# A change to a kernel

A Trainium2 kernel in raw Bass. Each change is traced through the code before it is run; then its result is given, and at the end why.

## The inputs

From the reference program:

~~~python
kernel_name = 'mk_conv_seq_d2_conv_nchw256_95fe4f'
~~~

The reference program's inputs, by name, type and shape:

~~~text
x: float32 [4, 256, 64, 64]
L0_conv_Wq: float32 [32, 256]
L0_conv_bq: float32 [32]
L0_conv_Wk: float32 [32, 256]
L0_conv_bk: float32 [32]
L0_conv_Wv: float32 [256, 256]
L0_conv_bv: float32 [256]
L0_conv_gamma: float32 [1]
L1_conv_theta_w: float32 [32, 256]
L1_conv_theta_b: float32 [32]
L1_conv_phi_w: float32 [32, 256]
L1_conv_phi_b: float32 [32]
L1_conv_g_w: float32 [128, 256]
L1_conv_g_b: float32 [128]
L1_conv_out_w: float32 [256, 128]
L1_conv_out_b: float32 [256]
L1_conv_gamma: float32 [1]
~~~

## The kernel

This version passes the check below. Parts that the changes do not touch are left out, as marked.

~~~python
from collections import namedtuple
from contextlib import ExitStack
import concourse.bass as bass
from concourse import mybir
B, C, N = 4, 256, 4096
P = 128
DK = C // 8
DV = C // 2
CT = C // P
R3 = 3 * DK
CH = 512
NCH = N // CH
SUBS = CH // P
IMG_W = 64
PW = IMG_W // 2
KT = (N // P, N // 4 // P)
KC = (N // CH, N // 4 // CH)
VT = (CT, 1)
WCOLS = 2 * P + C + DV
W_KQ, W_V, W_G = (0, P), 2 * P, 2 * P + C
COL_KQ, COL_BV, COL_BG, COL_BO, COL_G0, COL_G1 = (0, 1), 2, 4, 5, 7, 8
NCOLS = 9
RING, PRING = 4, 3
SRING = 2
AHEAD, SPLIT_AHEAD, SUM_AHEAD, SOFT = 3, 2, 2, 2
# ... lines 26 to 46 stand in the diff
    return TILE[g]
def chunk_no(l, b, n):
    return POSITION[l, b, n]
def chunk_before(l, b, n):
    i = POSITION[l, b, n]
    return SEQ[i - 1] if i else None
def wide(l, b, n):
    return l == 0 and n < (NCH - 2 if b + 1 < B else NCH - 1) and not (n == 0 and b > 0)
WIDE_NO = {chunk: i for i, chunk in enumerate(c for c in SEQ if wide(*c))}
SECOND_BEFORE = {chunk: sum(c[0] for c in SEQ[:i]) for i, chunk in enumerate(SEQ)}
def output_bank(l, n):
    return l * n % 2
def summed_in_pairs(l, b, n):
    prev = chunk_before(l, b, n)
    return l == 0 and (prev is None or prev[0] == 0)
def own_x1(b, c):
    return not (c == 0 and b > 0)
X_ORDER = [(0, 0, c) for c in range(ASLOTS, NCH)]
for _b in range(1, B):
    X_ORDER += [(0, _b, c) for c in (0, 1, 2, 3, 4, 6, 5, 7)] + [(2, _b, 6), (1, _b, 0)]
X_USE = {use: i for i, use in enumerate(X_ORDER)}
def replaced(l, b, n):
# ... lines 69 to 76 stand in the diff
ROUNDS0 = ((0, 2, (9, 3), (10, 1), (10, 3)), (0, 3, (11, 1), (12, 1), (12, 3)), (0, 4, (15, 3), (16, 1), (16, 3)),
           (0, 6, (18, 3), (19, 1), (20, 1)), (0, 5, (21, 3), (22, 1), (22, 3)), (0, 7, (22, 3), (23, 1), (23, 3)),
           (2, 6, (26, 3), (27, 1), (27, 3)))
KEYS0 = ((0, (2, 1), X1, (3, 1)), (1, (3, 3), X1, (4, 3)), (2, (12, 1), X1, (13, 1)), (3, (14, 1), X1, (15, 1)),
         (4, (18, 1), X1, (19, 1)), (6, (21, 1), X1, (22, 1)), (5, (23, 3), X1, (24, 3)), (7, (25, 3), X1, (26, 3)))
VALUES0 = ((0, 0, (2, 3), X2, (3, 3)), (0, 1, (4, 3), X2, (5, 3)), (1, 0, (6, 3), X2, (7, 3)),
           (1, 1, (8, 3), X2, (9, 3)), (2, 0, (13, 3), X2, (14, 3)), (2, 1, (15, 1), X2, (16, 1)),
           (3, 0, (17, 1), X2, (18, 1)), (3, 1, (18, 3), X2, (19, 3)), (4, 0, (20, 3), X2, (21, 1)),
           (4, 1, (21, 3), X2, (22, 3)), (5, 0, (24, 3), X2, (25, 3)), (5, 1, (26, 1), X2, (27, 1)),
           (6, 0, (28, 3), X2, (29, 3)), (6, 1, (30, 1), X2, (31, 1)))
VALUES0_NEXT = ((7, 0, (1, 1), X2, (2, 1)), (7, 1, (2, 3), X2, (3, 3)))
MAXIMA0 = ((0, ((7, 3, X0), (8, 1, X0), (8, 3, X0), (9, 3, X0))), (1, ((10, 3, X0), (11, 3, X0), (12, 1, X0), (12, 3, X0))),
           (2, ((14, 1, X0), (14, 3, X0), (15, 1, X0), (15, 3, X0))), (3, ((16, 3, X0), (17, 3, X0), (18, 1, X0), (18, 3, X0))),
           (4, ((20, 3, X0), (21, 1, X0), (21, 3, X0), (22, 3, X0))), (6, ((23, 3, X0), (24, 2, X0), (24, 3, X0), (25, 2, X0))),
           (5, ((25, 3, X0), (26, 1, X0), (26, 3, X0), (27, 1, X1))), (7, ((27, 1, X0), (27, 3, X1), (27, 3, X0), (28, 2, X0))))
MAXIMA1 = ((0, 3, X0), (1, 3, X0), (2, 3, X0), (3, 3, X0), (4, 1, X0), (5, 1, X0), (5, 3, X0), (6, 3, X0))
def make_plan():
    before, during, bank = {}, {}, {}
    def on(job, at):
        bank[job] = at
        return job
    def maxima(l, b, n, kc, sub, at):
        return on(Job("ST", l, b, n, kc * SUBS + sub), at)
# ... lines 100 to 104 left out
    def rounding(l, b, c):
        return [Job("X", l, b, c, 0)] + [Job("XL", l, b, c, k) for k in range(CT)]
    def put(g, place, *jobs):
        for job in jobs:
            during.setdefault(g, []).append(Entry(place, job))
# ... lines 110 to 112 left out
    for c in range(NCH):
        k, kl, v0, vl0, v1, vl1 = project0(0, c, [turn[(3 * c + i) % len(turn)] for i in range(3)])
        st = [maxima(0, 0, 0, c - 1, s, st_turn[(4 * c + s) % 3]) for s in range(SUBS)] if c else []
# ... lines 116 to 125 left out
    before[0] = begin
    def second_layer(g, b, c, x, xl, k1, k1k, k1m, g1, t1, t1l):
        put(g + x[0], x[1], Job("X", 1, b, c, 0))
        for k in range(CT):
            put(g + xl[k][0], xl[k][1], Job("XL", 1, b, c, k))
        put(g + k1[0], k1[1], on(Job("K1", 1, b, c, 0), X1))
        put(g + k1k[0], k1k[1], Job("K1K", 1, b, c, 0), Job("K1Q", 1, b, c, 0))
        put(g + k1m[0], k1m[1], Job("K1M", 1, b, c, 0), Job("K1L", 1, b, c, 0))
        put(g + g1[0], g1[1], on(Job("G1", 1, b, c, 0), g1[2]))
        put(g + t1[0], t1[1], on(Job("T1", 1, b, c, 0), t1[2]))
        put(g + t1l[0], t1l[1], Job("T1L", 1, b, c, 0))
        if own_x1(b, c):
            put(g + xl[1][0] + 1, 1, Job("XC", 1, b, c, 0))
# ... lines 139 to 141 left out
        for c, k, _, _, low_at in table:
            put(g + low_at[0], low_at[1], Job("V0L", 0, b, c, k))
        for c, k, at, where, _ in table:
            put(g + at[0], at[1], on(Job("V0", 0, b, c, k), where))
    def place_maxima(g, jobs, slots):
        for (l, b, n, kc, s), (t, place, at) in zip(jobs, slots, strict=True):
# ... lines 148 to 150 left out
    for l, b, n in SEQ:
        g = tile_no(l, b, n)
        prev = chunk_before(l, b, n)
        more = b + 1 < B
        if l == 1:
            continue
        last_of_image = n == NCH - 1
        first_of_later = n == 0 and b > 0
# ... lines 159 to 200 left out
        elif more:
            for r, c, at, *low_at in ROUNDS0:
                put(g + at[0], at[1], Job("X", r, b + 1, c, 0))
                for k in range(CT):
                    put(g + low_at[k][0], low_at[k][1], Job("XL", r, b + 1, c, k))
            second_layer(g, *prev[1:], (5, 1), ((6, 1), (6, 3)), (8, 1), (9, 1), (10, 1), (10, 1, X2), (12, 1, X2), (13, 1))
            for c, _, _, low_at in KEYS0:
                put(g + low_at[0], low_at[1], Job("K0L", 0, b + 1, c, 0))
            values0(g, b + 1, VALUES0)
            for c, at, where, _ in KEYS0:
                put(g + at[0], at[1], on(Job("K0", 0, b + 1, c, 0), where))
            place_maxima(g, of(1, b, 4, 0) + of(1, b, 5, 0), MAXIMA1)
            for c, slots in MAXIMA0:
                place_maxima(g, of(0, b + 1, 0, c), slots)
            put(g + 28, 3, Job("M", 0, b + 1, 0, 0))
        else:
            for i in range(NCH - 1):
# ... lines 218 to 254 stand in the diff
            elif more:
                first = (0, b + 1, 0)
                put(g, 3, on(Job("D2", *first, 0), X0))
                for k in range(CT):
                    put(g + 1 + 5 * k, 1, Job("N", *first, k))
                put(g + 1, 1, Job("M", 0, b + 1, 1, 0))
            put(g + KT[1] - 1, 2, on(Job("D1", 1, b, n, 0), X0))
            if n + 2 < NCH:
                for s, t in enumerate((1, 3, 5, 7)):
                    put(g + t, 3, maxima(1, b, n + 2, 1, s, X2))
    tail = (1, B - 1, NCH - 1)
    end = [on(Job("D2", *tail, 0), X0)]
    end += [on(Job("Z", *tail, k), (X0, X1)[k]) for k in range(CT)] + [Job("ZA", *tail, k) for k in range(CT)]
    for entries in during.values():
        entries.sort(key=lambda e: e.place)
    return before, during, end, bank
BEFORE, DURING, END, BANK = make_plan()
def job_order():
    for g in range(TILES):
        for job in BEFORE.get(g, ()):
            yield job
        for entry in DURING.get(g, ()):
            yield entry.job
    for job in END:
        yield job
# ... lines 280 to 285 stand in the diff
def last_read(job):
    if job.l == 1:
        return Job("G1", 1, job.b, job.c, 0)
    if job.l == 0 and rounded_late(job.b, job.c):
        return Job("K0", 0, job.b, job.c, 0)
    return Job("V0", 0, job.b, job.c, 1)
# ... lines 292 to 294 left out
ROUND, HIGH, KEY_NO, BIAS_NO = {}, {}, {}, {}
X_SLOT, X_READ = [], []
ROW_OF = {}
for _job in job_order():
    if _job in BANK:
        USE[_job] = USES[BANK[_job]]
        USES[BANK[_job]] += 1
# ... lines 302 to 320 left out
for _g, _jobs in BEFORE.items():
    for _job in _jobs:
        if _job in BANK and BANK[_job] >= S0:
            LAST_ON[_g, BANK[_job]] = _job
def build(nc, x_d, w_d, wo_d, cols_d, y_d):
# ... lines 326 to 330 left out
    spill_v = nc.dram_tensor("spill", [B, C, N], f32, kind="Internal").ap().rearrange("b (t p) n -> p (b t) n", p=P)
    ctx = ExitStack()
    with ctx:
        def sb(name, shape, dt=f32):
            return ctx.enter_context(nc.sbuf_tensor(name, shape, dt))
        def pb(name):
            return ctx.enter_context(nc.psum_tensor(name, [P, CH], f32))
        def sem(name):
# ... lines 339 to 348 stand in the diff
        xh = [sb(f"xh{i}", [P, CT, CH], f32r) for i in range(2)]
        xl = [sb(f"xl{i}", [P, CT, CH], f32r) for i in range(2)]
        w_sb = prob[:, :, :].rearrange("p i c -> p (i c)")[:, 0:CT * WCOLS].rearrange("p (t m) -> p t m", t=CT)
        wh = sb("wh", [P, CT, WCOLS], f32r)
        wl = sb("wl", [P, CT, WCOLS], f32r)
        wo = sb("wo", [DV, C])
        cols = sb("cols", [P, NCOLS])
        gbv = sb("gbv", [P, CT])
        cb = sb("cb", [P, CT])
        ident = sb("ident", [P, P])
        ones = sb("ones", [P, 1])
        mx0 = sb("mx0", [P, SUBS, KC[0]])
        mx1 = sb("mx1", [P, NCH, SUBS, KC[1]])
        nm_cols, nm_turned = sb("nm_cols", [P, DK], f32r), sb("nm_turned", [P, DK])
        psums, psums_l = sb("psums", [P, CH], f32r), sb("psums_l", [P, CH], f32r)
        ones_r = sb("ones_r", [P, P], f32r)
        rsum = sb("rsum", [P, SUBS])
        osb = sb("osb", [P, CT, CH])
# ... lines 367 to 372 stand in the diff
        aux = (pb("aux0"), pb("aux1"), o_ps[1], *s_ps, pb("aux2"), o_ps[0], acc)
        w_in, cols_in = sem("w_in"), sem("cols_in")
        xa_in = [sem(f"xa_in{i}") for i in range(ASLOTS)]
        xa_out = [sem(f"xa_out{i}") for i in range(ASLOTS)]
        xp_in = [sem(f"xp_in{i}") for i in range(PSLOTS)]
        pool_setup, dve_setup, act_setup, pe_setup = (
            sem("pool_setup"), sem("dve_setup"), sem("act_setup"), sem("pe_setup"))
        s_full, p_ready, ph_ready, pl_ready = sem("s_full"), sem("p_ready"), sem("ph_ready"), sem("pl_ready")
        av_done, acc_done = sem("av_done"), sem("acc_done")
        full = [sem(f"full{i}") for i in range(len(aux))]
        free = [sem(f"free{i}") for i in range(len(aux))]
        xh_ready, xl_ready, high_ready = sem("xh_ready"), sem("xl_ready"), sem("high_ready")
# ... lines 385 to 390 stand in the diff
        low_sums, inverted = sem("low_sums"), sem("inverted")
        psums_ready, o_act, o_dve = sem("psums_ready"), sem("o_act"), sem("o_dve")
# ... lines 393 to 398 stand in the diff
        def key_chunk(b, c):
            return chunk((c - b) % KSLOTS)
        def key_tile(l, b, t):
            if l:
                return slice(t * P, (t + 1) * P)
            at = (t // SUBS - b) % KSLOTS * CH + t % SUBS * P
            return slice(at, at + P)
        def image0(b, n):
            return b * NCH + n
# ... lines 408 to 416 left out
        def wait(eng, sem_, value):
            if value > 0:
                eng.wait_ge(sem_, value)
        def wait_full(eng, job):
            eng.wait_ge(full[BANK[job]], USE[job] + 1)
        def wait_free(eng, job):
            eng.wait_ge(free[BANK[job]], USE[job] + 1)
        def wait_scaled(eng, l, b, c):
            wait_free(eng, Job("D1" if wide(l, b, c) else "D2", l, b, c, 0))
        KQ_K, KQ_Q, NM = slice(0, 2 * DK), slice(2 * DK, R3), slice(R3, R3 + 2)
        Q_PAD = slice(2 * DK, P)
        K1, LK, LQ = slice(0, DK), slice(2 * DK, R3), slice(DK, 2 * DK)
        block = ctx.enter_context(nc.Block())
        @block.sync
        def _(sp):
            def load_x(i):
# ... lines 433 to 436 left out
                dst, loaded, _ = x_of(l, b, c)
                source = spill_v if l == 1 else x_v
                sp.dma_start(dst[:, :, :], source[:, b * CT:(b + 1) * CT, chunk(c)]).then_inc(loaded, 16)
# ... lines 440 to 446 left out
            def load_a(l, b, n):
                slot, _ = a_slot(l, b, n)
                source = spill_v if l else x_v
                sp.dma_start(xa[slot][:, :, :], source[:, b * CT:(b + 1) * CT, chunk(n)]).then_inc(xa_in[slot], 16)
            def store_a(l, b, n):
                slot, turn = a_slot(l, b, n)
                target = y_v if l else spill_v
                if l:
                    sp.wait_ge(y_ready, image0(b, n) + 1)
                    wait_free(sp, Job("Z", 1, b, n, 1))
                elif own_x1(b, n):
                    sp.wait_ge(bias_ready, BIAS_NO[Job("XC", 1, b, n, 0)] + 1)
                else:
                    sp.wait_ge(x1_ready, CT * image0(b, n) + CT)
                sp.dma_start(target[:, b * CT:(b + 1) * CT, chunk(n)], xa[slot][:, :, :]).then_inc(xa_out[slot], 16)
# ... lines 462 to 467 left out
            def entry(job):
# ... lines 469 to 475 left out
                elif name == "M":
# ... lines 477 to 479 left out
                    for q in range(SUBS):
                        sp.dma_start(row[:, :, q, :], nm_turned[q * DK:q * DK + 2 * SUBS, :]).then_inc(nm_in, 16)
# ... lines 482 to 488 left out
            with nc.allow_non_contiguous_dma(reason="rows of one value per partition"):
                for g in range(TILES):
# ... lines 491 to 493 left out
                    if l == 1 and n == 2 and t == 0 and b + 1 < B:
                        load_x(X_USE[1, b + 1, 0])
                    for job in BEFORE.get(g, ()):
                        entry(job)
                        if job.name == "XC":
                            late.setdefault(g + 2, []).append((0, *job[2:4]))
                    for e in DURING.get(g, ()):
                        entry(e.job)
                        _, l, b, c, k = e.job
                        if e.job.name == "ZA" and k == CT - 1 or e.job.name == "N" and k == CT - 1 and not own_x1(b, c):
                            late.setdefault(g + 2, []).append((l, b, c))
                        elif e.job.name == "XC" and own_x1(b, c):
                            late.setdefault(g + 2, []).append((0, b, c))
                for job in END:
                    entry(job)
            for slot in range(ASLOTS):
# ... lines 510 to 516 stand in the diff
            nc.gpsimd.memset(ones_r[:, :].bitcast(f32), 1.0)
            nc.gpsimd.memset(nm_cols[:, :].bitcast(f32), 0.0)
            pool.wait_ge(pool_setup, 2)
            nc.gpsimd.affine_select(out=ident[:, :], in_=ident[:, :], compare_op=ALU.not_equal, fill=1.0,
                                    base=0, pattern=[[-1, P]], channel_multiplier=1).then_inc(pool_setup, 1)
            def split_prob(h):
# ... lines 523 to 525 left out
                nc.gpsimd.tensor_tensor(out=prob_l[:, i, :], in0=prob[:, i, :], in1=prob_h[:, h % RING, :].bitcast(f32),
                                        op=ALU.subtract).then_inc(pl_ready, 1)
            def entry(job):
                name, l, b, c, k = job
                if name == "XL":
                    r = ROUND[Job("X", l, b, c, 0)]
                    src = x_of(l, b, c)[0]
                    pool.wait_ge(xh_ready, r + 1)
                    nc.gpsimd.tensor_tensor(out=xl[X_SLOT[r]][:, k, :], in0=src[:, k, :],
                                            in1=xh[X_SLOT[r]][:, k, :].bitcast(f32),
                                            op=ALU.subtract).then_inc(xl_ready, 1)
# ... lines 537 to 544 stand in the diff
                    if k == 0:
                        pool.wait_ge(normed, image0(b, c) + 1)
                    else:
                        wait_scaled(pool, 0, b, c)
                    nc.gpsimd.tensor_tensor(out=xa[slot][:, k, :], in0=osb[:, k, :], in1=xa[slot][:, k, :],
                                            op=ALU.add).then_inc(x1_ready, 1)
                elif name == "ZA" and k == 0:
# ... lines 552 to 554 left out
                    nc.gpsimd.tensor_tensor(out=xa[slot][:, k, :], in0=zc[:, k, :], in1=xa[slot][:, k, :],
                                            op=ALU.add).then_inc(y_ready, 1)
# ... lines 557 to 566 left out
        def _(act):
            act.dma_start(w_sb, w_v).then_inc(w_in, 16)
            act.dma_start(wo[:, :], wo_d).then_inc(cols_in, 16)
            act.dma_start(cols[:, :], cols_d).then_inc(cols_in, 16)
            act.wait_ge(cols_in, 32)
            for ct in range(CT):
                nc.scalar.activation(gbv[:, ct:ct + 1], cols[:, COL_BV + ct:COL_BV + ct + 1], ACT.Copy,
                                     scale=cols[:, COL_G0:COL_G0 + 1]).then_inc(act_setup, 1)
            def exps(h):
# ... lines 576 to 579 left out
                nc.scalar.activation(prob[:, h % PRING, :], s_ps[s][:, :], ACT.Exp).then_inc(p_ready, 1)
                wait(act, av_done, h - RING + 1)
                nc.scalar.activation(prob_h[:, i, :], s_ps[s][:, :], ACT.Exp).then_inc(ph_ready, 1)
            def copy_o(l, b, n):
                act.wait_ge(av_done, tile_no(l, b, n, KT[l] - 1) + 1)
                prev = chunk_before(l, b, n)
                if prev is not None:
                    if prev[0] == 0:
                        act.wait_ge(x1_ready, CT * image0(*prev[1:]) + CT)
                    else:
                        wait_scaled(act, *prev)
                nc.scalar.activation(osb[:, 0, :], o_ps[output_bank(l, n)][:, :], ACT.Copy).then_inc(o_act, 1)
            def copy_acc(l, b, n):
# ... lines 593 to 595 left out
                act.wait_ge(acc_done, tile_no(l, b, n, KT[l] - 1) + 1)
# ... lines 597 to 599 left out
                nc.scalar.activation(psums[:, :] if wide(l, b, n) else zc[:, 0, :], acc[:, :],
                                     ACT.Copy).then_inc(psums_ready, 1)
            def biased(l, dst, src, rows):
                return nc.scalar.activation(dst, src, ACT.Identity, bias=cols[rows, COL_KQ[l]:COL_KQ[l] + 1])
            def entry(job):
                name, l, b, c, k = job
                bank = aux[BANK[job]] if job in BANK else None
                if name == "X":
                    r = ROUND[job]
                    src, loaded, count = x_of(l, b, c)
                    if l == 1 and own_x1(b, c):
                        act.wait_ge(x1_ready, CT * image0(b, c) + CT)
# ... lines 612 to 615 left out
                    nc.scalar.activation(xh[X_SLOT[r]][:, :, :], src[:, :, :], ACT.Copy).then_inc(xh_ready, 1)
                elif name == "XB":
                    slot, turn = a_slot(0, b, c)
                    act.wait_ge(xa_in[slot], 16 * (turn + 1))
                    if image0(b, c) < ASLOTS:
                        act.wait_ge(xl_ready, CT * ROUND[Job("X", 0, 0, c, 0)] + CT)
                    for ct in range(CT):
                        nc.scalar.activation(xa[slot][:, ct, :], xa[slot][:, ct, :], ACT.Identity,
                                             bias=gbv[:, ct:ct + 1]).then_inc(xb_ready, 1)
                elif name in ("K0", "K1Q"):
                    q = queries[:, q_slot(l, b, c), :]
                    if l:
                        job = Job("K1", 1, b, c, 0)
                        bank = aux[BANK[job]]
                    wait_full(act, job)
# ... lines 631 to 655 stand in the diff
                        act.wait_ge(xl_ready, CT * ROUND[Job("X", 1, b, c, 0)] + CT)
                    else:
                        slot, turn = a_slot(1, b, c)
                        act.wait_ge(xa_in[slot], 16 * (turn + 1))
                    nc.scalar.activation(xa[slot][:, 1, :], xa[slot][:, 1, :], ACT.Identity,
                                         bias=cb[:, 1:2]).then_inc(bias_ready, 1)
                elif name == "Z" and k == 0:
                    j = image0(b, c)
# ... lines 664 to 666 left out
                    nc.scalar.activation(zc[:, k, :], bank[:, :], ACT.Identity, bias=cb[:, k:k + 1],
                                         scale=cols[:, COL_G1:COL_G1 + 1]).then_inc(free[BANK[job]], 1)
            act.wait_ge(act_setup, 2)
            for g in range(TILES):
                l, b, n, t = tile_at(g)
                if t == 0 and g:
                    copy_o(*chunk_before(l, b, n))
# ... lines 674 to 677 left out
                if t == KT[l] - SUM_AHEAD:
                    copy_acc(l, b, n)
                for h in begun_at(g, AHEAD):
                    exps(h)
                for e in DURING.get(g, ()):
                    entry(e.job)
            copy_o(1, B - 1, NCH - 1)
            for job in END:
# ... lines 686 to 692 stand in the diff
            nc.vector.tensor_tensor(out=wl[:, :, :], in0=w_sb, in1=wh[:, :, :].bitcast(f32),
                                    op=ALU.subtract).then_inc(dve_setup, 1)
            dve.wait_ge(cols_in, 32)
            dve.wait_ge(pe_setup, 1)
            nc.vector.tensor_tensor(out=cb[:, :], in0=cols[:, COL_BO:COL_BO + CT], in1=aux[X0][:, 0:CT],
                                    op=ALU.add).then_inc(dve_setup, 1)
            dve.wait_ge(dve_setup, 3)
            nc.vector.tensor_scalar(cb[:, :], cb[:, :], cols[:, COL_G1:COL_G1 + 1], None,
                                    ALU.mult).then_inc(dve_setup, 1)
            def add_prob(h):
# ... lines 703 to 714 left out
                elif t == 1 and summed_in_pairs(l, b, n):
                    nc.vector.tensor_tensor(out=acc[:, :], in0=prob[:, (h - 1) % PRING, :], in1=prob[:, i, :],
                                            op=ALU.add).then_inc(acc_done, 2)
                else:
                    dve.wait_ge(acc_done, h)
                    nc.vector.tensor_tensor(out=acc[:, :], in0=prob[:, i, :], in1=acc[:, :],
                                            op=ALU.add).then_inc(acc_done, 1)
            def copy_o(b, n):
                dve.wait_ge(av_done, tile_no(0, b, n, KT[0] - 1) + 1)
                prev = chunk_before(0, b, n)
                if prev is not None:
                    if prev[0] == 0:
                        dve.wait_ge(x1_ready, CT * image0(*prev[1:]) + CT)
                    else:
                        wait_full(dve, Job("Z", *prev, CT - 1))
                nc.vector.tensor_copy(osb[:, 1, :], o_ps[1][:, :]).then_inc(o_dve, 1)
            def low(dst, src, scalar, hi):
                if scalar is None:
                    return nc.vector.tensor_tensor(out=dst, in0=src, in1=hi.bitcast(f32), op=ALU.subtract)
                return nc.vector.scalar_tensor_tensor(out=dst, in0=src, scalar=scalar, in1=hi.bitcast(f32),
                                                      op0=ALU.add, op1=ALU.subtract)
# ... lines 736 to 744 left out
            def maximum(job):
                _, l, b, n, k = job
                bank = aux[BANK[job]]
                kc, sub = divmod(k, SUBS)
                dst = mx1[:, n, sub, kc:kc + 1] if l else mx0[:, sub, kc:kc + 1]
                wait_full(dve, job)
                ins = nc.vector.tensor_reduce(out=dst, in_=bank[:, :], axis=AX.X, op=ALU.max)
                if LAST_MAX[l, b, n] != job:
                    ins.then_inc(free[BANK[job]], 1)
# ... lines 754 to 761 left out
                nc.vector.tensor_tensor(out=lo, in0=nm, in1=hi.bitcast(f32), op=ALU.subtract).then_inc(free[BANK[job]], 1)
                dve.wait_ge(free[BANK[job]], USE[job] + 1)
                wait(dve, nm_in, 16 * SUBS * ROW_OF[rows])
                nc.vector.transpose(out=nm_turned[:, :], in_=nm_cols[:, :].bitcast(f32)).then_inc(nm_turn, 1)
            def entry(job):
                name, l, b, c, k = job
                bank = aux[BANK[job]] if job in BANK else None
                if name == "ST":
                    maximum(job)
                elif name == "PL":
                    dve.wait_ge(psums_ready, chunk_no(l, b, c) + 1)
                    nc.vector.tensor_tensor(out=psums_l[:, :], in0=acc[:, :], in1=psums[:, :].bitcast(f32),
                                            op=ALU.subtract).then_inc(low_sums, 1)
                elif name == "D1" and not wide(l, b, c):
                    wait_full(dve, job)
                    nc.vector.reciprocal(rsum[:, :], bank[:, 0:SUBS]).then_inc(free[BANK[job]], 1)
                elif name == "R":
                    sums = Job("D1", l, b, c, 0)
                    bank = aux[BANK[sums]]
                    wait_full(dve, sums)
                    at = slice(k * P, (k + 1) * P)
                    nc.vector.reciprocal(bank[:, at], bank[:, at]).then_inc(inverted, 1)
                elif name == "D2":
# ... lines 785 to 787 left out
                    else:
                        sums = Job("D1", l, b, c, 0)
                        dve.wait_ge(inverted, SUBS * (WIDE_NO[l, b, c] + 1))
# ... lines 791 to 793 left out
                    if l == 0:
                        for ct in range(CT):
                            if ct == 1:
                                dve.wait_ge(o_dve, image0(b, c) + 1)
# ... lines 798 to 801 left out
                    else:
                        if prev[0] == 0:
                            dve.wait_ge(x1_ready, CT * image0(*prev[1:]) + CT)
# ... lines 805 to 808 left out
                elif name == "ZA" and k == 1:
                    slot, turn = a_slot(1, b, c)
                    dve.wait_ge(xa_in[slot], 16 * (turn + 1))
                    if not own_x1(b, c):
                        dve.wait_ge(bias_ready, BIAS_NO[Job("XC", 1, b, c, 0)] + 1)
                    product = Job("Z", 1, b, c, 1)
                    wait_full(dve, product)
                    nc.vector.scalar_tensor_tensor(
                        out=xa[slot][:, 1, :], in0=aux[BANK[product]][:, :], scalar=cols[:, COL_G1:COL_G1 + 1],
                        in1=xa[slot][:, 1, :], op0=ALU.mult, op1=ALU.add).then_inc(free[BANK[product]], 1)
                elif name == "G1":
                    wait_full(dve, job)
                    prev = image0(b, c) - 1
                    if prev >= 0:
                        wait_full(dve, Job("T1", 1, prev // NCH, prev % NCH, 0))
                    pool_max(gpool[:, :], bank[:, :]).then_inc(free[BANK[job]], 1)
                elif name == "K1":
                    wait_full(dve, job)
                    prev = image0(b, c) - 1
                    if prev >= 0:
# ... lines 829 to 840 stand in the diff
                    q = queries[:, q_slot(l, b, c), :]
# ... lines 842 to 848 stand in the diff
                    low(q[LQ, :], bank[KQ_Q, :], cols[KQ_Q, COL_KQ[l]:COL_KQ[l] + 1],
                        q[KQ_Q, :]).then_inc(free[BANK[src_job]], 1)
                elif name == "V0L" and not raw(b, k):
# ... lines 852 to 864 stand in the diff
                if t == 0 and prev is not None and prev[0] == 0:
                    copy_o(*prev[1:])
                for job in BEFORE.get(g, ()):
                    entry(job)
                entries_first = t == KT[l] - SUM_AHEAD or l == 0 and n == NCH - 1 and b + 1 < B
# ... lines 870 to 880 left out
        def _(pe):
            mm = nc.tensor.matmul
            pe.wait_ge(cols_in, 32)
            for ct in range(CT):
                last = mm(aux[X0][:, ct:ct + 1], wo[:, ct * P:(ct + 1) * P], cols[:, COL_BG:COL_BG + 1],
                          start=True, stop=True)
            last.then_inc(pe_setup, 1)
            pe.wait_ge(dve_setup, 2)
            pe.wait_ge(pool_setup, 3)
            def scores(h):
                l, b, n, t = tile_at(h)
                if t == 0:
                    pe.wait_ge(nm_in, 16 * SUBS * (ROW_OF[Job("M", l, b, n, 0)] + 1))
# ... lines 894 to 903 stand in the diff
                    if t == 0:
# ... lines 905 to 914 stand in the diff
                            pe.wait_ge(o_dve, image0(*((b + 1, 0) if b + 1 < B else (b, NCH - 1))) + 1)
                        if (h, O0) in LAST_ON:
                            wait_free(pe, LAST_ON[h, O0])
                    if n == 0:
                        wait_free(pe, Job("T1", 1, b, t, 0) if l else Job("V0", 0, b, t // SUBS, t % SUBS // 2))
                        if l == 0 and raw(b, t % SUBS // 2):
                            pe.wait_ge(raw_low, t // SUBS + 1)
                    pe.wait_ge(ph_ready, h + 1)
                elif t == 0 and chunk_before(l, b, n) is not None and chunk_before(l, b, n)[0] == 1:
# ... lines 924 to 934 stand in the diff
                first = True
                pe.wait_ge(xh_ready, r + 1)
                for kt in range(CT):
                    for w in (wh, wl):
                        mm(dst, w[:, kt, w0:w0 + width], xh[X_SLOT[r]][:, kt, :], start=first, stop=False)
                        first = False
                for kt in range(CT):
                    pe.wait_ge(xl_ready, CT * r + kt + 1)
                    last = mm(dst, wh[:, kt, w0:w0 + width], xl[X_SLOT[r]][:, kt, :], start=False, stop=kt == CT - 1)
                return last
            def entry(job):
                if job not in BANK:
                    return
                name, l, b, c, k = job
                at, dst = BANK[job], aux[BANK[job]]
                wait(pe, free[at], USE[job])
                if at == O0 and b > 0:
                    pe.wait_ge(o_act, chunk_no(0, b, NCH - 1) + 1)
                if name == "ST":
# ... lines 954 to 964 stand in the diff
                        mm(dst[:, :], ones_r[:, :], psums[:, :], start=True, stop=False)
                        pe.wait_ge(low_sums, WIDE_NO[l, b, c] + 1)
                        last = mm(dst[:, :], ones_r[:, :], psums_l[:, :], start=False, stop=True)
                    for s in range(0 if wide(l, b, c) else SUBS):
                        last = mm(dst[:, s:s + 1], zc[:, 0, s * P:(s + 1) * P], ones[:, 0:1], start=True, stop=True)
                elif name == "D2":
                    wait_free(pe, Job("D1", l, b, c, 0))
                    for s in range(SUBS):
                        last = mm(dst[:, s * P:(s + 1) * P], rsum[:, s:s + 1].broadcast_to([P, P]), ident[:, :],
                                  start=True, stop=True)
                elif name == "Z":
                    wait_scaled(pe, l, b, c)
                    last = mm(dst[:, :], wo[:, k * P:(k + 1) * P], osb[:, 1, :], start=True, stop=True)
                elif name in ("K0", "K1"):
                    last = conv(dst[:, :], W_KQ[l], P, ROUND[Job("X", l, b, c, 0)])
                elif name == "G1":
                    last = conv(dst[:, :], W_G, DV, ROUND[Job("X", 1, b, c, 0)])
                elif name == "T1":
                    wait_free(pe, Job("G1", 1, b, c, 0))
                    last = nc.tensor.transpose(dst[:, 0:P], gpool[:, :], ident[:, :])
                elif name == "V0":
                    r = ROUND[Job("X", 2 if rounded_late(b, c) else 0, b, c, 0)]
                    pe.wait_ge(xl_ready, CT * r + CT)
                    for i in range(2):
                        pos = slice((2 * k + i) * P, (2 * k + i + 1) * P)
                        part = dst[:, i * C:(i + 1) * C]
# ... lines 991 to 995 left out
                        for kt in range(CT):
                            last = mm(part, xl[X_SLOT[r]][:, kt, pos], wh[:, kt, W_V:W_V + C], start=False,
                                      stop=kt == CT - 1)
                last.then_inc(full[at], 1)
# ... lines 1000 to 1023 left out
def kernel(x, L0_conv_Wq, L0_conv_bq, L0_conv_Wk, L0_conv_bk, L0_conv_Wv, L0_conv_bv, L0_conv_gamma,
# ... lines 1025 to 1036 left out
    cols = np.zeros((P, NCOLS), np.float32)
# ... lines 1038 to 1057 left out
~~~

## The check

Each version is built for the chip and then run in the instruction-level simulator with its race detector on. The run must end, and the outputs must be finite and agree with the reference within bounds. A version can fail by a data race, a semaphore race, a deadlock, NaN or inf, wrong values, a read of memory that it has not written, or a refusal by the build. The simulator fills memory that was never written with NaN and refuses most reads of bytes that still belong to an earlier tile.

## Change 1, to the kernel above

~~~diff
--- before.py
+++ after.py
@@ -26,21 +26,24 @@
 QSLOTS, KSLOTS = 16, KC[0] + 1
 ASLOTS, PSLOTS = 3, 2
 X0, X1, Y, S0, S1, X2, O0, A = range(8)
+HELD = 2
+KSLOTS_SPARE = (NCH - (B - 1)) % KSLOTS
 Job = namedtuple("Job", "name l b c k")
 Entry = namedtuple("Entry", "place job")
 def sequence():
     order = [(0, 0, n) for n in range(NCH)]
     for b in range(B - 1):
         order.append((0, b + 1, 0))
-        order += [(1, b, n) for n in range(NCH)]
+        held = HELD if b + 2 == B else 0
+        order += [(1, b, n) for n in range(NCH - held)]
         order += [(0, b + 1, n) for n in range(1, NCH)]
+        order += [(1, b, n) for n in range(NCH - held, NCH)]
     return order + [(1, B - 1, n) for n in range(NCH)]
 SEQ = sequence()
 TILE = [(*chunk, t) for chunk in SEQ for t in range(KT[chunk[0]])]
 TILES = len(TILE)
 START = {tile[:3]: g for g, tile in enumerate(TILE) if tile[3] == 0}
 POSITION = {chunk: i for i, chunk in enumerate(SEQ)}
-GATE = START[1, B - 1, 0]
 def tile_no(l, b, n, t=0):
     return START[l, b, n] + t
 def tile_at(g):
@@ -69,8 +72,6 @@
     return l == 0 and n == 0 and b > 0
 def begin_step(h, ahead):
     l, b, n, t = tile_at(h)
-    if h >= GATE:
-        return max(h - ahead, GATE)
     return max(h - ahead, START[l, b, n] - SOFT if replaced(l, b, n) else 0)
 def begun_at(g, ahead):
     return [h for h in range(g, min(g + ahead + 1, TILES)) if begin_step(h, ahead) == g]
@@ -218,37 +219,40 @@
                 place_maxima(g, of(1, b, i, 0), [(t, 3, X0) for t in range(i * SUBS, (i + 1) * SUBS)])
         if wide(0, b, n):
             put(g + KT[0] - SUM_AHEAD, 3, Job("PL", 0, b, n, 0))
-        if (more or not last_of_image) and not first_of_later:
+        if last_of_image and not more:
+            second_layer(g + KT[0], b, n, (2, 3), ((3, 1), (3, 3)), (5, 1), (6, 1), (7, 1), (6, 1, X2), (8, 1, X2), (9, 1))
+        if n == 1 and not more:
+            put(g + 2, 1, Job("KO", 1, b, 0, 0))
+        if not first_of_later:
             put(g + KT[0], 1, on(Job("D1", 0, b, n, 0), X1))
         else:
             put(g + KT[0] - 1, 2, on(Job("D1", 0, b, n, 0), X1))
-    b, c = B - 1, NCH - 1
-    last = (0, b, c)
-    d2 = on(Job("D2", *last, 0), X0)
-    k1, g1 = on(Job("K1", 1, b, c, 0), X0), on(Job("G1", 1, b, c, 0), S0)
-    t1 = on(Job("T1", 1, b, c, 0), S0)
-    st = [maxima(1, b, 0, 1, s, (X1, O0, S1, X2)[s]) for s in range(SUBS)]
-    add = [Job("N", *last, k) for k in range(CT)]
-    rnd = rounding(1, b, c)
-    k1k, k1q, k1m, k1l = (Job(name, 1, b, c, 0) for name in ("K1K", "K1Q", "K1M", "K1L"))
-    t1l = Job("T1L", 1, b, c, 0)
-    st_next = [maxima(1, b, 1, 1, s, (X0, O0, X1, X2)[s]) for s in range(SUBS)]
-    before[GATE] = [d2, *add, *rnd, k1, k1k, g1, k1m, t1, *st, Job("M", 1, b, 0, 0), Job("XC", 1, b, c, 0), k1q, k1l,
-                    t1l, *st_next, Job("M", 1, b, 1, 0)]
     for b in range(B):
         more = b + 1 < B
         for n in range(NCH):
             g = tile_no(1, b, n)
             if n == 0 and not own_x1(b, 0):
                 put(g + 4, 1, Job("XC", 1, b, 0, 0))
-            if n:
-                prev = (1, b, n - 1)
+            prev = chunk_before(1, b, n)
+            if prev[0]:
                 put(g, 3, on(Job("D2", *prev, 0), X0))
                 for k in range(CT):
                     put(g + 2 + k, 3, on(Job("Z", *prev, k), (X0, X1)[k]))
                     put(g + 3 + 2 * k, 3, Job("ZA", *prev, k))
+            if n:
                 if n + 1 < NCH:
                     put(g, 1, Job("M", 1, b, n + 1, 0))
+                if prev[0] == 0:
+                    put(g, 3, on(Job("D2", *prev, 0), X0))
+                    for k in range(CT):
+                        put(g + 1, 1 + 2 * k, Job("N", *prev, k))
+                elif b + 2 == B and n == NCH - 1:
+                    for s, (t, place, at) in enumerate(((0, 1, X1), (1, 1, X1), (1, 3, X2), (2, 1, X1))):
+                        put(g + t, place, maxima(1, b + 1, 0, 1, s, at))
+                    put(g + 2, 3, Job("M", 1, b + 1, 0, 0))
+                    for s in range(SUBS):
+                        put(g + 2 + s, 3, maxima(1, b + 1, 1, 1, s, X2))
+                    put(g + 6, 1, Job("M", 1, b + 1, 1, 0))
                 if n in (4, 5) and not more:
                     for i in range(2):
                         put(g + 1 + i, 1, maxima(1, b, NCH - 1, 0, 2 * (n - 4) + i, X1))
@@ -280,6 +284,8 @@
 def x_slot(job):
     if job.l == 2:
         return 1
+    if job.l == 1 and job.b == B - 1:
+        return 0
     return (0, 1, 1, 0, 1, 1, 0, 0)[job.c] if job.l == 0 and job.b else job.c % 2
 def rounded_late(b, c):
     return b > 0 and c == NCH - 2
@@ -339,10 +345,10 @@
             return ctx.enter_context(nc.semaphore(name))
         xa = [sb(f"xa{i}", [P, CT, CH]) for i in range(ASLOTS)]
         xp = [sb(f"xp{i}", [P, CT, CH]) for i in range(PSLOTS)]
-        keys = (sb("keys0", [P, KSLOTS * CH], f32r), sb("keys1", [P, KT[1] * P], f32r))
+        keys0, keys1 = (sb("keys0", [P, KSLOTS * CH], f32r), sb("keys1", [P, KT[1] * P], f32r))
         queries = sb("queries", [P, QSLOTS, CH], f32r)
-        vh = (sb("vh0", [P, KT[0], C], f32r), sb("vh1", [P, KT[1], DV], f32r))
-        vl = (sb("vl0", [P, KT[0], C], f32r), sb("vl1", [P, KT[1], DV], f32r))
+        vh0, vh1 = sb("vh0", [P, KT[0], C], f32r), sb("vh1", [P, KT[1], DV], f32r)
+        vl0, vl1 = sb("vl0", [P, KT[0], C], f32r), sb("vl1", [P, KT[1], DV], f32r)
         prob = sb("prob", [P, PRING, CH])
         prob_h = sb("prob_h", [P, RING, CH], f32r)
         prob_l = sb("prob_l", [P, PRING, CH], f32r)
@@ -367,6 +373,18 @@
         zc = sb("zc", [P, CT, CH])
         gpool = sb("gpool", [P, P])
         ppool = sb("ppool", [2 * DK, P])
+        def in_tiles(tile):
+            return tile[:, :, :].rearrange("p t (u m) -> p (t u) m", m=DV)
+        vh_end, vl_end = in_tiles(xh[1]), in_tiles(xl[1])
+        keys_end = keys0[:, KSLOTS_SPARE * CH:(KSLOTS_SPARE + 1) * CH], wh[:, :, W_V:W_V + 2 * P]
+        def key1_tile(b, t):
+            if b + 1 < B:
+                return keys1[:, t * P:(t + 1) * P]
+            if t < SUBS:
+                return keys_end[0][:, t * P:(t + 1) * P]
+            return keys_end[1][:, t % SUBS // 2, t % 2 * P:(t % 2 + 1) * P]
+        def values(l, b):
+            return (vh0, vl0) if l == 0 else (vh1, vl1) if b + 1 < B else (vh_end, vl_end)
         s_ps = [pb(f"s_ps{i}") for i in range(SRING)]
         o_ps = [pb(f"o_ps{i}") for i in range(2)]
         acc = pb("acc")
@@ -385,6 +403,7 @@
         xb_ready, x1_ready, y_ready = sem("xb_ready"), sem("x1_ready"), sem("y_ready")
         raw_low = sem("raw_low")
         ppool_ready, key1_ready = sem("ppool_ready"), sem("key1_ready")
+        ones_again = sem("ones_again")
         key_high, bias_ready = sem("key_high"), sem("bias_ready")
         mx_chain, rsum_ready, normed = sem("mx_chain"), sem("rsum_ready"), sem("normed")
         nm_turn, nm_in = sem("nm_turn"), sem("nm_in")
@@ -393,6 +412,8 @@
         def chunk(n):
             return slice(n * CH, (n + 1) * CH)
         def q_slot(l, b, n):
+            if l and b == B - 1 and n == NCH - HELD:
+                return n
             if n == NCH - 1:
                 return n if b % 2 == 0 else QSLOTS - 1
             return l * NCH + n
@@ -510,7 +531,7 @@
                 sp.wait_ge(xa_out[slot], 16 * len(SEQ[slot::ASLOTS]))
         @block.gpsimd
         def _(pool):
-            nc.gpsimd.memset(keys[0][R3:P, :].bitcast(f32), 1.0).then_inc(pool_setup, 1)
+            nc.gpsimd.memset(keys0[R3:P, :].bitcast(f32), 1.0).then_inc(pool_setup, 1)
             pool.wait_ge(pool_setup, 1)
             nc.gpsimd.memset(ident[:, :], 0.0).then_inc(pool_setup, 1)
             nc.gpsimd.memset(ones[:, :], 1.0)
@@ -537,8 +558,8 @@
                 elif name == "V0L" and raw(b, k):
                     at = c * SUBS + 2 * k
                     wait_free(pool, Job("V0", 0, b, c, k))
-                    nc.gpsimd.tensor_tensor(out=vl[0][:, at:at + 2, :], in0=zc[:, c % 2, :].rearrange("p (t m) -> p t m", t=2),
-                                            in1=vh[0][:, at:at + 2, :].bitcast(f32), op=ALU.subtract).then_inc(raw_low, 1)
+                    nc.gpsimd.tensor_tensor(out=vl0[:, at:at + 2, :], in0=zc[:, c % 2, :].rearrange("p (t m) -> p t m", t=2),
+                                            in1=vh0[:, at:at + 2, :].bitcast(f32), op=ALU.subtract).then_inc(raw_low, 1)
                 elif name == "N":
                     slot, _ = a_slot(0, b, c)
                     pool.wait_ge(xb_ready, CT * image0(b, c) + CT)
@@ -631,25 +652,25 @@
                     if l == 0:
                         if b and c:
                             act.wait_ge(s_full, tile_no(0, b - 1, NCH - 1, SUBS * c - 1) + 1)
-                        biased(0, keys[0][KQ_K, key_chunk(b, c)], bank[KQ_K, :], KQ_K).then_inc(key_high, 1)
+                        biased(0, keys0[KQ_K, key_chunk(b, c)], bank[KQ_K, :], KQ_K).then_inc(key_high, 1)
                     biased(l, q[Q_PAD, :], bank[Q_PAD, :], Q_PAD)
                     biased(l, q[0:DK, :], bank[KQ_Q, :], KQ_Q).then_inc(high_ready, 1)
                 elif name == "K1K":
                     act.wait_ge(ppool_ready, image0(b, c) + 1)
-                    biased(1, keys[1][KQ_K, c * P:(c + 1) * P], ppool[:, :], KQ_K).then_inc(high_ready, 1)
+                    biased(1, key1_tile(b, c)[KQ_K, :], ppool[:, :], KQ_K).then_inc(high_ready, 1)
                 elif name == "V0":
                     wait_full(act, job)
                     at = c * SUBS + 2 * k
                     if b:
                         act.wait_ge(av_done, tile_no(0, b - 1, NCH - 1, at + 1) + 1)
-                    nc.scalar.activation(vh[0][:, at:at + 2, :], bank[:, :].rearrange("p (t m) -> p t m", t=2),
+                    nc.scalar.activation(vh0[:, at:at + 2, :], bank[:, :].rearrange("p (t m) -> p t m", t=2),
                                          ACT.Copy).then_inc(high_ready, 1)
                     if raw(b, k):
                         wait(act, raw_low, c - 1)
                         nc.scalar.activation(zc[:, c % 2, :], bank[:, :], ACT.Copy).then_inc(free[BANK[job]], 1)
                 elif name == "T1":
                     wait_full(act, job)
-                    nc.scalar.activation(vh[1][:, c, :], bank[:, 0:P], ACT.Copy).then_inc(high_ready, 1)
+                    nc.scalar.activation(values(1, b)[0][:, c, :], bank[:, 0:P], ACT.Copy).then_inc(high_ready, 1)
                 elif name == "XC":
                     if own_x1(b, c):
                         slot, _ = a_slot(0, b, c)
@@ -686,7 +707,7 @@
                 entry(job)
         @block.vector
         def _(dve):
-            nc.vector.memset(keys[1][R3:P, :].bitcast(f32), 1.0)
+            nc.vector.memset(keys1[R3:P, :].bitcast(f32), 1.0)
             dve.wait_ge(w_in, 16)
             nc.vector.tensor_copy(wh[:, :, :], w_sb).then_inc(dve_setup, 1)
             dve.wait_ge(dve_setup, 1)
@@ -829,12 +850,15 @@
                         dve.wait_ge(high_ready, HIGH[Job("K1K", 1, prev // NCH, prev % NCH, 0)] + 1)
                         dve.wait_ge(key1_ready, prev + 1)
                     pool_max(ppool[:, :], bank[KQ_K, :]).then_inc(ppool_ready, 1)
+                elif name == "KO":
+                    wait_full(dve, Job("V0", 0, b, NCH - 1, 1))
+                    nc.vector.memset(keys_end[1][R3:P, :, :].bitcast(f32), 1.0).then_inc(ones_again, 1)
                 elif name == "K1M":
                     at = slice(c * P, (c + 1) * P)
                     dve.wait_ge(high_ready, HIGH[Job("K1K", 1, b, c, 0)] + 1)
                     dve.wait_ge(ppool_ready, image0(b, c) + 1)
-                    low(keys[1][LK, at], ppool[K1, :], cols[K1, COL_KQ[1]:COL_KQ[1] + 1],
-                        keys[1][K1, at]).then_inc(key1_ready, 1)
+                    low(key1_tile(b, c)[LK, :], ppool[K1, :], cols[K1, COL_KQ[1]:COL_KQ[1] + 1],
+                        key1_tile(b, c)[K1, :]).then_inc(key1_ready, 1)
                 elif name in ("K0L", "K1L"):
                     src_job = Job(name[:2], l, b, c, 0)
                     bank = aux[BANK[src_job]]
@@ -842,7 +866,7 @@
                     if l == 0:
                         dve.wait_ge(key_high, KEY_NO[src_job] + 1)
                         at = key_chunk(b, c)
-                        low(keys[0][LK, at], bank[K1, :], cols[K1, COL_KQ[0]:COL_KQ[0] + 1], keys[0][K1, at])
+                        low(keys0[LK, at], bank[K1, :], cols[K1, COL_KQ[0]:COL_KQ[0] + 1], keys0[K1, at])
                         dve.wait_ge(high_ready, HIGH[src_job] + 1)
                     else:
                         dve.wait_ge(high_ready, HIGH[Job("K1Q", 1, b, c, 0)] + 1)
@@ -852,13 +876,14 @@
                     src_job = Job("V0", 0, b, c, k)
                     at = c * SUBS + 2 * k
                     dve.wait_ge(high_ready, HIGH[src_job] + 1)
-                    low(vl[0][:, at:at + 2, :], aux[BANK[src_job]][:, :].rearrange("p (t m) -> p t m", t=2), None,
-                        vh[0][:, at:at + 2, :]).then_inc(free[BANK[src_job]], 1)
+                    low(vl0[:, at:at + 2, :], aux[BANK[src_job]][:, :].rearrange("p (t m) -> p t m", t=2), None,
+                        vh0[:, at:at + 2, :]).then_inc(free[BANK[src_job]], 1)
                 elif name == "T1L":
                     src_job = Job("T1", 1, b, c, 0)
                     dve.wait_ge(high_ready, HIGH[src_job] + 1)
-                    low(vl[1][:, c, :], aux[BANK[src_job]][:, 0:P], None,
-                        vh[1][:, c, :]).then_inc(free[BANK[src_job]], 1)
+                    high_part, low_part = values(1, b)
+                    low(low_part[:, c, :], aux[BANK[src_job]][:, 0:P], None,
+                        high_part[:, c, :]).then_inc(free[BANK[src_job]], 1)
             for g in range(TILES):
                 l, b, n, t = tile_at(g)
                 prev = chunk_before(l, b, n)
@@ -894,10 +919,10 @@
                 wait(pe, ph_ready, h - SRING + 1)
                 if (begin_step(h, AHEAD), S0 + h % SRING) in LAST_ON:
                     wait_free(pe, LAST_ON[begin_step(h, AHEAD), S0 + h % SRING])
-                mm(s_ps[h % SRING][:, :], keys[l][:, key_tile(l, b, t)], queries[:, q_slot(l, b, n), :],
+                mm(s_ps[h % SRING][:, :], key1_tile(b, t) if l else keys0[:, key_tile(l, b, t)], queries[:, q_slot(l, b, n), :],
                    start=True, stop=True).then_inc(s_full, 1)
-            def value(parts, l, t, ct):
-                return parts[l][:, t, ct * P:(ct + 1) * P]
+            def value(part, l, b, t, ct):
+                return values(l, b)[part][:, t, ct * P:(ct + 1) * P]
             def attend(h, ct):
                 l, b, n, t = tile_at(h)
                 if ct == 0:
@@ -905,10 +930,12 @@
                         prev = chunk_before(l, b, n)
                         if prev is None:
                             wait_free(pe, LAST_ON_Y[b])
-                        elif l == 0 or n == 0:
+                        elif l == 0 or n == 0 or prev[0] == 0:
                             pe.wait_ge(o_act, chunk_no(l, b, n) - prev[0])
-                        elif n > 1:
+                        elif n > 1 or b + 1 == B:
                             pe.wait_ge(o_act, chunk_no(l, b, n) - 1)
+                        if l == 1 and b + 2 == B and n == NCH - 1:
+                            pe.wait_ge(o_dve, image0(b + 1, NCH - 1) + 1)
                         if l == 0 and prev is not None and prev[0] == 0:
                             pe.wait_ge(o_dve, image0(*prev[1:]) + 1)
                         if l == 1 and n == 1:
@@ -924,11 +951,11 @@
                     pe.wait_ge(o_act, chunk_no(l, b, n))
                 i, low_at = h % RING, h % PRING
                 out = o_ps[ct if l == 0 else output_bank(l, n)]
-                mm(out[:, :], value(vh, l, t, ct), prob_h[:, i, :], start=t == 0, stop=False)
+                mm(out[:, :], value(0, l, b, t, ct), prob_h[:, i, :], start=t == 0, stop=False)
                 if ct == 0:
                     pe.wait_ge(pl_ready, h + 1)
-                mm(out[:, :], value(vh, l, t, ct), prob_l[:, low_at, :], start=False, stop=False)
-                last = mm(out[:, :], value(vl, l, t, ct), prob_h[:, i, :], start=False, stop=t == KT[l] - 1)
+                mm(out[:, :], value(0, l, b, t, ct), prob_l[:, low_at, :], start=False, stop=False)
+                last = mm(out[:, :], value(1, l, b, t, ct), prob_h[:, i, :], start=False, stop=t == KT[l] - 1)
                 if ct == VT[l] - 1:
                     last.then_inc(av_done, 1)
             def conv(dst, w0, width, r):
@@ -954,11 +981,19 @@
                     kc, sub = divmod(k, SUBS)
                     if l:
                         pe.wait_ge(key1_ready, image0(b, 4 * kc + 3) + 1)
+                        if b + 1 == B:
+                            pe.wait_ge(ones_again, 1)
                     else:
                         wait_free(pe, Job("K0", 0, b, kc, 0))
                     wait_free(pe, Job("K1" if l else "K0", l, b, c, 0))
-                    last = mm(dst[:, :], queries[:, q_slot(l, b, c), sub * P:(sub + 1) * P],
-                              keys[l][:, chunk(kc) if l else key_chunk(b, kc)], start=True, stop=True)
+                    q = queries[:, q_slot(l, b, c), sub * P:(sub + 1) * P]
+                    if l and b + 1 == B and kc:
+                        last = mm(dst[:, :].rearrange("p (t m) -> p t m", t=2), q, keys_end[1], start=True, stop=True)
+                    elif l and b + 1 == B:
+                        last = mm(dst[:, :], q, keys_end[0], start=True, stop=True)
+                    else:
+                        last = mm(dst[:, :], q, keys1[:, chunk(kc)] if l else keys0[:, key_chunk(b, kc)],
+                                  start=True, stop=True)
                 elif name == "D1":
                     pe.wait_ge(psums_ready, chunk_no(l, b, c) + 1)
                     if wide(l, b, c):
~~~

### Trace

1. Hunks in order.
- `HELD = 2`, `KSLOTS_SPARE` and `sequence()`: for b=2 the order becomes (0,3,0), (1,2,0..5), (0,3,1..7), (1,2,6), (1,2,7), then (1,3,0..7). `GATE` goes.
- `begin_step` loses its gate clause.
- `make_plan`: the `before[GATE]` block goes. Chunk (0,3,7) gets a `second_layer` at +KT[0], there is a new job `KO`, D1/D2/N for (0,3,7) move into (1,2,6), and maxima and M for (1,3,0) and (1,3,1) move into (1,2,7).
- `x_slot`: X(1,3,c) always takes slot 0.
- Buffers: tuples are split into `keys0`, `keys1`, `vh0` and so on. Image 3's layer-1 keys go to a spare slot of `keys0` and to `wh[:, :, W_V:W_V+2P]`; its values go to `xh[1]` and `xl[1]`.
- New semaphore `ones_again`; `q_slot(1,3,6)` becomes 6.
- The engines use `key1_tile` and `values`; `attend` gets changed o_act waits and an o_dve wait; ST has three forms.

2. Key space, first half. `KSLOTS`=9 and `KSLOTS_SPARE`=(8-3)%9=5. For b=3, `(c-3)%9` gives 6,7,8,0,1,2,3,4, so slot 5 is unused. For b=2, slot 5 is chunk 7. Can the scores of (0,2,7) still read it when K1K(3,0) writes? K1K waits `ppool_ready`, which follows the DVE's `wait_full` on K1(3,0), which PE issues after those scores. The Trainium skill states that matmuls complete in program order, so the read has ended. Rows 96:128 hold the ones from `memset(keys0[R3:P, :]...)`; K1K writes rows 0:64 and K1M rows 64:96. Closed.

3. Key space, second half. `W_V`=256, `W_V+2*P`=512=`W_G`, so the G weights and K1 columns 128:256 survive. Tiles t=4..7 give `t % SUBS // 2` = 0,0,1,1 and halves 0,1,0,1, which cover [P,2,256]. Who last reads the V columns? V0(0,3,7,1), for which `KO` waits with `wait_full(dve, Job("V0", 0, b, NCH - 1, 1))`. The placing call for `VALUES0_NEXT` is left out, but attention in (0,3,0) at t=30,31 waits `wait_free` on this V0, so it cannot come after (0,3,0) without hanging the passing order, which has (0,3,0) in the same relation. `KO` is at (0,3,1)+2. ACT's writes for c=4..7 come in (0,3,5) and later, behind K1, hence behind every V0 on PE.

4. Ones in that half. `KO` writes partitions 96:128 on DVE, an aligned start and the same dtype handling as the `keys1` memset. The readers are ST with kc=1, behind `pe.wait_ge(ones_again, 1)`, and scores t≥4 behind those ST on the same PE queue. The ST output, `dst` seen as [P,2,256], is 512 contiguous fp32 in one bank, and its moving operand has the same shape. Legal.

5. Value space. `in_tiles` makes [P,8,128] of [P,2,512]. T1(3,0) writes `xh[1]` and T1L writes `xl[1]`. Does any X still take slot 1 then? X(1,3,c) is forced to 0. X(0,3,c) and X(2,3,6) feed K0/V0 of image 3, and X(1,2,7) feeds K1/G1 of image 2; all of these are needed before (1,2,0) or by (0,3,0). GpSimd's read of `xh[1]` is ordered by the `xl_ready` wait in `conv`. ACT's T1 write waits for full of T1, later on PE than those convs. Closed.

6. Slot 0 for consecutive X(1,3,c). `last_read` for l==1 is G1. Each chunk's G1 falls before the next chunk's X: c=6 is handled within (0,3,7), c=7 at (1,2,6)+(2,3). The exact wait is in left-out lines, but it is derived from `ROUND`/`X_READ`, filled in job order.

7. Queries. (1,2,6) has slot 14 and is read late, so (1,3,6) may not have 14; it gets 6, where (0,3,6) has finished by (0,3,7), when K1(3,6) runs. (1,2,7) has slot 7; (0,3,7) and (1,3,7) have 15, the latter written at (1,2,6)+6 after the scores of (0,3,7). (1,3,0..5) take 8..13, last read by (1,2,5). No overlap.

8. `mx1` is indexed by n only. M(1,2,6) is at (1,2,5) tile 0, before the (1,3,6) kc=0 maxima in (0,3,7) tiles 24..27. M(1,2,7) is at (1,2,6) tile 0, before (1,3,7) kc=0 at (1,3,4). For (1,3,0) and (1,3,1) kc=0 is in (0,3,7) and kc=1 in (1,2,7). Each chunk gets eight maxima and one M.

9. The transition, by tile. In (1,2,6): D1(0,3,7) in X1 at 0; D2 in X0 at 0; N at 1; X at 2; XL at 3; XC at 4; K1 in X1 at 5; K1K/K1Q and G1 (X2) at 6; K1M/K1L at 7. T1 in X2 is at (1,2,7) tile 0 and T1L at 1. ST with kc=1 needs `key1_ready` 32, from K1M one tile earlier. X2 goes T1 (0), T1L (1, place 1), ST (1, place 3). M(1,3,0) is at 2, and scores(1,3,0,0) begin at tile 5. Can PE wait on something behind itself? X waits for x1_ready, from N, from D2, all earlier. No cycle shows.

10. Output banks. (1,2,6) uses o_ps[0]; `prev[0] == 0` makes it wait o_act = chunk_no, the copy of (0,3,7). (1,2,7) uses o_ps[1], which (0,3,7) ct=1 filled: DVE's copy is awaited by `o_dve, image0(b + 1, NCH - 1) + 1` = 32. (1,3,0) on o_ps[0] waits chunk_no-1, covering (1,2,6). (1,3,1) on o_ps[1] now waits chunk_no-1 through `b + 1 == B`, covering (1,2,7). (0,3,1) ct=0 waits chunk_no-1, covering (1,2,4) on bank 0; ct=1 waits chunk_no, covering (1,2,5).

11. Counters. y_ready by `image0`: 21, 22, 23, 24 in the order (1,2,5), (1,2,6), (1,2,7), (1,3,0). x1_ready and normed follow layer-0 order. ROW_OF and BIAS_NO come from job order. ZA for (1,2,6) is in (1,2,7) and for (1,2,7) in (1,3,0), through `if prev[0]`. For (1,2,5) the D2/Z belong in (0,3,1), in left-out lines; `prev` there is `chunk_before`, but whether those lines use it cannot be read.

12. Slots of `xa`. (0,3,7) and (1,3,0) share one, three positions apart. XC(3,7) at (1,2,6)+4 starts the store and queues the reload for tile 6, while (1,3,0) uses the tile in its own chunk. (1,2,6) reuses the slot of (0,3,5), stored in (0,3,6). Nothing early.

13. `copy_acc` into `zc` for (1,2,6) after the non-wide (0,3,7): its waits are left out; the shape (layer-1 chunk after a non-wide layer-0 chunk) already exists as (1,b,0) after (0,b+1,0). D1(0,3,7) is at tile 0 and the copy at tile 6, with intervening D2 and N waits giving an order through x1_ready in ACT's own X entry at tile 2. Closed by `act.wait_ge(x1_ready, ...)`.

14. Weighing. No fault follows from the printed lines. The riskiest access is the reuse of the V columns of `wh` as keys, closed by KO's `wait_full` and `ones_again`; the second is o_ps[1] in (1,2,7), closed by the added o_dve wait. Residual risk lies in left-out planning lines that might name (1,b,7) explicitly. The forecast is a pass.

Verdict before the run: it passes the check (chance of passing: 82 in 100).

### Result

The version deadlocked.

~~~text
DeadlockException: Deadlock detected!
simulate(): machine quiescent with 6 timeline(s) still parked — deadlock:
  Core 0: ACT waits for PE, PE waits for ACT.
  Core 0: ACT is stuck at I-12273 (EventSemaphore, just before kernel.py:601): s_full (Sem114) is 981 and must be >= 982. PE I-38763 (Matmult, kernel.py:922) would add 1, but comes 2 instructions after I-38760, where PE is stuck; 298 more instructions would add to it.
  Core 0: PE is stuck at I-38760 (EventSemaphore, just before kernel.py:995): free0 (Sem128) is 744 and must be >= 745. ACT I-13841 (Activation, kernel.py:688) would add 1, but comes 803 instructions after I-12273, where ACT is stuck; 196 more instructions would add to it.
  Core 0: PL is stuck at I-4184 (EventSemaphore, just before kernel.py:547): ph_ready (Sem116) is 981 and must be >= 982. ACT I-12276 (Activation, kernel.py:603) would add 1, but comes 2 instructions after I-12273, where ACT is stuck; 298 more instructions would add to it.
  Core 0: DVE is stuck at I-20894 (StreamTranspose, kernel.py:786): nm_in (Sem152) is 3136 and must be >= 3520. SP I-610 (DMACopy, kernel.py:502) would add 16, but comes 4 instructions after I-604, where SP is stuck; 59 more instructions would add to it.
  Core 0: SP is stuck at I-604 (EventSemaphore, just before kernel.py:482): y_ready (Sem141) is 21 and must be >= 22. PL I-4191 (TensorTensor, kernel.py:576) would add 1, but comes 5 instructions after I-4184, where PL is stuck; 10 more instructions would add to it.
~~~

## Trying a fix

The root is the DVE line: nm_in is 3136 = 64*49, but the transpose wants 3520 = 64*55. That transpose runs with a chunk's last maximum. For (1,2,7) this is kc=1 at (1,2,5) tile 7. Its "M", however, is put at (1,2,6), which sequence() moved behind (0,3,1..7). Counted in job order, M(0,3,2) to M(0,3,7) likely take rows 49 to 54 and M(1,2,7) takes 55. DVE therefore waits for rows whose maxima it has yet to compute. PE then lacks a release of bank X0 (free0 at 744), ACT and PL starve, and SP lacks y_ready 22. A repair must make the M order match the last-maximum order: M(1,2,7) belongs directly after (1,2,5). The other moved pairs, (1,3,0) and (1,3,1), already match.

~~~diff
--- before.py
+++ after.py
@@ -242,5 +242,5 @@
             if n:
                 if n + 1 < NCH:
-                    put(g, 1, Job("M", 1, b, n + 1, 0))
+                    put(tile_no(1, b, n - 1) + KT[1], 1, Job("M", 1, b, n + 1, 0))
                 if prev[0] == 0:
                     put(g, 3, on(Job("D2", *prev, 0), X0))
~~~

For every adjacent pair the new place equals the old one; only M(1,2,7) moves, to (0,3,1) tile 0. It becomes row 49, and its transpose needs 3136, which is there. Its query slot 7 has no other user then, since (0,3,7) has slot 15. The remaining risk is a second fault in the later transition, at (1,2,6) and (1,2,7), which the run never reached and which rests partly on left-out waits. A pass is the likelier end. Chance of passing: 72 in 100.

The patched version passed the check.

The run confirms the order: with M(1,2,7) at (0,3,1) tile 0 the whole sequence ends and passes, the later transition included (the patched version was not run on a chip). The patch cures the fault, adds no wait, keeps the reordering and gives up nothing. The row numbers rested on left-out lines and were marked likely; the message's counts, 49 and 55 rows, and the pass agree with them.

## Why change 1 failed

The rule is that `nm_turned` is one buffer, filled by DVE in `maximum` and emptied by SP at job `M`, so both queues must take the chunks in one order. The kernel before the change ran (1,b,5) to (1,b,7) with no layer-0 chunk between, so the orders agreed. A chip would hang too: the code's own wait can never be met.

The trace in hindsight. Steps 8 and 11 hold in what they say of `M`, but each stopped one question short. Step 8 had M(1,2,7) rightly at "(1,2,6) tile 0" and tested it only against `mx1`. Step 11 closed with "ROW_OF and BIAS_NO come from job order", without asking whether DVE turns rows in that order. The printed DVE `entry` sends "ST" to `maximum` and shows no "M" branch, and the tail of `maximum` transposes there. Numbering the rows once by last ST and once by `M` would have shown the mismatch.

Step 9's "No cycle shows" covered only the tiles at (1,2,6) and (1,2,7), while DVE parks at the last ST placed in (1,2,5) and PE and ACT stop in (0,3,1). Step 14's claim that no fault follows from the printed lines therefore fell too.

To carry over. When chunks are reordered, number the uses of a single staging buffer separately in its producer's queue order and its consumer's order, and check that a wait on the consumer's count never covers uses whose production is queued behind it.
